# A change to a kernel

A Trainium2 kernel in raw Bass. Each change is traced through the code before it is run; then its result is given, and at the end why.

## The inputs

From the reference program:

~~~python
kernel_name = 'mk_macaron_d2_jaxref_r8_6a3c23'
~~~

The reference program's inputs, by name, type and shape:

~~~text
L0_attn_hidden_states: float32 [1, 1024, 512]
L0_attn_Wq: float32 [512, 4096]
L0_attn_bq: float32 [4096]
L0_attn_Wk: float32 [512, 4096]
L0_attn_bk: float32 [4096]
L0_attn_Wv: float32 [512, 4096]
L0_attn_bv: float32 [4096]
L0_attn_Wo: float32 [4096, 512]
L0_attn_bo: float32 [512]
L0_attn_gq: float32 [4096]
L0_attn_gk: float32 [4096]
L0_ffn_w12: float32 [1024, 512]
L0_ffn_b12: float32 [1024]
L0_ffn_w3: float32 [512, 512]
L0_ffn_b3: float32 [512]
L1_attn_Wq: float32 [4096, 512]
L1_attn_bq: float32 [4096]
L1_attn_Wk: float32 [1024, 512]
L1_attn_bk: float32 [1024]
L1_attn_Wv: float32 [1024, 512]
L1_attn_bv: float32 [1024]
L1_attn_Wo: float32 [512, 4096]
L1_attn_M: float32 [8, 128, 128]
L1_attn_z: float32 [8, 128]
L1_ffn_w_gate: float32 [1376, 512]
L1_ffn_w_up: float32 [1376, 512]
L1_ffn_w_down: float32 [512, 1376]
~~~

## The kernel

This version passes the check below. Parts that the changes do not touch are left out, as marked.

~~~python
from contextlib import ExitStack
import concourse.bass as bass
from concourse import mybir
F32 = mybir.dt.float32
F32R = mybir.dt.float32r
ALU = mybir.AluOpType
ACT = mybir.ActivationFunctionType
AX = mybir.AxisListType
P = 128
TOK = 1024
DM = 512
NT = TOK // P
KB = DM // P
HALF = 512
NH = TOK // HALF
# ... lines 16 to 20 left out
HEADS = 32
HD = 128
INNER = HEADS * HD
GROUP = HALF // HD
NGROUPS = HEADS // GROUP
# ... lines 26 to 31 left out
KVH = 8
# ... lines 33 to 36 left out
LINE = 32
def whole(n):
    return (n + LINE - 1) // LINE * LINE
def wait(eng, sem, value):
    if isinstance(value, int) and value <= 0:
        return
    eng.wait_ge(sem, value)
class Core:
    def __init__(self, nc, ctx):
# ... lines 46 to 48 left out
        self.cols_in = ctx.enter_context(nc.semaphore("cols_in"))
        self.x = ctx.enter_context(nc.sbuf_tensor("x", [P, NT, DM], F32))
        self.ident = ctx.enter_context(nc.sbuf_tensor("ident", [P, P], F32))
        self.ln = LayerNormBuffers(nc, ctx)
        self.half = self.ln.small[:, 5 * NT:5 * NT + 1]
        self.first = Chunk(nc, ctx, "first")
        self.second_raw = ctx.enter_context(nc.sbuf_tensor("second_raw", [P, CHUNK], F32))
        self.ps = [ctx.enter_context(nc.psum_tensor(f"ps{i}", [P, 2 * HALF], F32)) for i in range(4)]
# ... lines 57 to 64 stand in the diff
        s = self.sem_ctx.enter_context(self.nc.semaphore(name))
        self.sems.append(s)
        return s
    def open_block(self, ctx):
        nc = self.nc
# ... lines 70 to 77 left out
        block = ctx.enter_context(nc.Block())
        @block.gpsimd
        def _(pool):
            for a, b in zip(starts, ends):
                nc.gpsimd.sem_clear(range(a, b))
        return block
    def bank(self, b):
        return self.ps[b // 2][:, (b % 2) * HALF:(b % 2 + 1) * HALF]
class Chunk:
    def __init__(self, nc, ctx, name, n=CHUNK, raw=None):
        self.raw = raw or ctx.enter_context(nc.sbuf_tensor(f"{name}_raw", [P, n], F32))
        self.hi = ctx.enter_context(nc.sbuf_tensor(f"{name}_hi", [P, n], F32R))
        self.lo = ctx.enter_context(nc.sbuf_tensor(f"{name}_lo", [P, n], F32R))
    def parts(self, c, n=P):
        return self.hi[:, c:c + n], self.lo[:, c:c + n]
class Prefetch:
    def __init__(self, core, ctx, tag, following):
        self.nc, self.first, self.second_raw = core.nc, core.first, core.second_raw
        self.src, self.second = following[0], following[1] if len(following) > 1 else None
        self.n = self.src.shape[-1]
        self.s_second = core.semaphore(f"{tag}_second_in")
        self.s_in, self.s_hi, self.s_lo = (core.semaphore(f"{tag}_first_{n}") for n in ("in", "hi", "lo"))
    def load(self, sp):
        sp.dma_start(self.first.raw[:, :self.n], self.src).then_inc(self.s_in, 16)
        if self.second is not None:
            sp.dma_start(self.second_raw[:, :self.n], self.second).then_inc(self.s_second, 16)
            sp.wait_ge(self.s_second, 16)
# ... lines 105 to 108 left out
    def low(self, eng, engine):
        eng.wait_ge(self.s_hi, 1)
        engine.tensor_tensor(self.first.lo[:, :self.n], self.first.raw[:, :self.n],
                                     self.first.hi[:, :self.n], ALU.subtract).then_inc(self.s_lo, 1)
class LayerNormBuffers:
    def __init__(self, nc, ctx):
        def sb(name, shape, dt=F32):
            return ctx.enter_context(nc.sbuf_tensor(f"ln_{name}", shape, dt))
# ... lines 117 to 121 left out
        self.hi = sb("xT_hi", [P, KB, TOK], F32R)
        self.lo = sb("xT_lo", [P, KB, TOK], F32R)
class LayerNorm:
    STEPS = NT + 3
    def __init__(self, core, ctx, tag, banks, prefetch, ahead, ahead_at=NT):
        self.ahead_at = ahead_at
        self.prefetch, self.first_products = prefetch, ahead(core)
        self.core, self.nc, self.banks, b = core, core.nc, banks, core.ln
        self.stats, self.meanvar, self.var, self.sd, self.r0, self.corr, self.rstd, self.xn, self.hi, self.lo = (
            b.stats, b.meanvar, b.var, b.sd, b.r0, b.corr, b.rstd, b.xn, b.hi, b.lo)
        def sem(name):
            return core.semaphore(f"{tag}_ln_{name}")
# ... lines 134 to 153 left out
    def normalise(self, v, k):
        nc = self.nc
        t = k - 2
        if 0 <= t < NT:
            v.wait_ge(self.s_rstd, t + 1)
            wait(v, self.s_T, t - 1)
            nc.vector.tensor_scalar(self.xn[:, t % 2, :], self.core.x[:, t, :], self.meanvar[:, t, 0:1],
                                    self.rstd[:, t:t + 1], ALU.subtract, ALU.mult).then_inc(self.s_xn, 1)
        for t in [k - 3] if k < NT else {NT + 1: [NT - 3], NT + 2: [NT - 2, NT - 1]}.get(k, []):
            if t >= 0:
                v.wait_ge(self.s_hi, t + 1)
                nc.vector.tensor_tensor(self.lo[:, :, t * P:(t + 1) * P], self._psum(t),
                                        self.hi[:, :, t * P:(t + 1) * P], ALU.subtract).then_inc(self.s_lo, 1)
# ... lines 167 to 175 left out
    def newton(self, pool, k):
        nc = self.nc
        t = k - 1
        if 0 <= t < NT:
            c = slice(t, t + 1)
            pool.wait_ge(self.s_r0, t + 1)
            nc.gpsimd.tensor_tensor(self.corr[:, c], self.var[:, c], self.r0[:, c], ALU.mult).then_inc(self.s_corr, 1)
# ... lines 183 to 248 left out
def setup_block(core, ins, following, ahead):
    nc = core.nc
    with ExitStack() as ctx:
# ... lines 252 to 254 left out
        ln = LayerNorm(core, ctx, "setup", (6, 7), prefetch, ahead)
        block = core.open_block(ctx)
        @block.sync
        def _(sp):
            for t in range(NT):
                sp.dma_start(core.x[:, t, :], ins["x"][t * P:(t + 1) * P, :]).then_inc(loaded[t], 16)
# ... lines 261 to 291 left out
def ffn0_block(core, ins, tag, following, ahead):
    nc = core.nc
    x, xT = core.x, core.ln
    with ExitStack() as ctx:
        def sb(name, shape, dt=F32):
            return ctx.enter_context(nc.sbuf_tensor(f"{tag}_{name}", shape, dt))
        def sem(name):
            return core.semaphore(f"{tag}_{name}")
        prefetch = Prefetch(core, ctx, tag, following)
        ln = LayerNorm(core, ctx, tag, (6, 7), prefetch, ahead)
# ... lines 302 to 322 left out
        def _(sp):
            sp.dma_start(b12, ins["b12T"]).then_inc(bias_in, 16)
            sp.dma_start(b3[:], ins["b3"].partition_broadcast(P)).then_inc(b3_in, 16)
            for b in range(2, MB0):
                wait(sp, w_lo_done, b - 2)
                sp.dma_start(w[b % 2].raw[:], ins["w12"][b]).then_inc(w_in[b % 2], 16)
                if b == 2:
                    sp.dma_start(w3[:], ins["w3T"]).then_inc(w3_in, 16)
# ... lines 331 to 334 left out
        def _(pool):
            pool.wait_ge(b3_in, 16)
            nc.gpsimd.tensor_tensor(b3[:], b3[:], core.half.broadcast_to([P, DM]), ALU.mult).then_inc(biased, 1)
            pool.wait_ge(biased, 1)
            for u, (mb, th) in enumerate(units):
                nc.gpsimd.tensor_tensor(x[:, u, :], x[:, u, :], b3[:], ALU.add).then_inc(biased, 1)
# ... lines 341 to 350 left out
        def _(v):
            for u, (mb, th) in enumerate(units):
                x1, x2 = core.bank(2 * (u % 2)), core.bank(2 * (u % 2) + 1)
                if th == 0 and mb + 1 < MB0:
                    v.wait_ge(w_hi_done, mb + 1)
                    nxt = w[(mb + 1) % 2]
                    nc.vector.tensor_tensor(nxt.lo[:], nxt.raw[:], nxt.hi[:], ALU.subtract).then_inc(w_lo_done, 1)
# ... lines 358 to 370 left out
            for k in range(ln.STEPS):
                ln.vector_first(v, k)
                if k < NT:
                    v.wait_ge(down_done, k + 1)
                    v.wait_ge(biased, k + 2)
                    nc.vector.scalar_tensor_tensor(out=x[:, k, :], in0=core.bank(4 + k % 2), scalar=0.5,
                                                   in1=x[:, k, :], op0=ALU.mult, op1=ALU.add).then_inc(added, 1)
# ... lines 378 to 380 left out
        def _(act):
            def w_split(b):
                wait(act, w_in[b % 2], 16 * (b // 2))
                wait(act, up_done, NH * (b - 1) - 1)
                nc.scalar.activation(w[b % 2].hi[:], w[b % 2].raw[:], ACT.Copy).then_inc(w_hi_done, 1)
            def split(u):
                mb, th = units[u]
                act.wait_ge(h_done, u + 1)
                nc.scalar.activation(h_hi[:, mb, tok(th)], h[:, u % 2, :], ACT.Copy).then_inc(h_hi_done, 1)
            for u, (mb, th) in enumerate(units):
# ... lines 391 to 398 left out
                nc.scalar.activation(sig[:, u % 2, :], core.bank(2 * (u % 2)), ACT.Sigmoid,
                                     bias=b12[:, mb:mb + 1]).then_inc(sig_done, 1)
                if th == 0:
                    act.wait_ge(w3_in, 16)
                    nc.scalar.activation(w3_hi[:, mb, :], w3[:, mb, :], ACT.Copy).then_inc(w3_hi_done, 1)
# ... lines 404 to 409 left out
        def _(pe):
# ... lines 411 to 428 left out
            for k in range(ln.STEPS):
                if k < NT:
                    pe.wait_ge(h_lo_done, NH * (MB0 - 1) + k * P // HALF + 1)
# ... lines 432 to 434 left out
def qkv_block(core, ins, scratch):
    nc = core.nc
    with ExitStack() as ctx:
        def sb(name, shape, dt=F32):
            return ctx.enter_context(nc.sbuf_tensor(f"qkv_{name}", shape, dt))
        def sem(name):
            return core.semaphore(f"qkv_{name}")
        Q, K, V = range(3)
        UNITS = 8
        xT = core.ln
        w = [sb(f"w{t}", [P, KB, HALF]) for t in range(3)]
# ... lines 446 to 463 stand in the diff
        k_in, q_in, bo_in, bv_in = sem("k_in"), sem("q_in"), sem("bo_in"), sem("bv_in")
        kn_done, k0_hi_done = sem("kn_done"), sem("k0_hi_done")
# ... lines 466 to 472 stand in the diff
                body(g)
# ... lines 474 to 479 stand in the diff
                wait(sp, w_hi_done, (g - 1) * 3 + t + 1)
                wait(sp, w_lo_done, (g - 1) * 3 + t + 1)
                sp.dma_start(w[t][:], weights[t][bass.ds(g, 1)].rearrange("a p k n -> p (a k) n"))\
                    .then_inc(w_in[t], 16)
            load(0, Q)
            sp.dma_start(bo[:], ins["bo"].partition_broadcast(P)).then_inc(bo_in, 16)
# ... lines 486 to 518 stand in the diff
                act.wait_ge(w_in[t], (g + 1) * 16)
# ... lines 520 to 525 stand in the diff
                    if t < V:
                        split(n + 1, t + 1, g)
                    elif not is_last(g):
                        split(n + 1, Q, g + 1)
                    for u in range(UNITS):
# ... lines 531 to 539 stand in the diff
            act.wait_ge(kn_done, 1)
            nc.scalar.activation(core.first.hi[:], core.kn[:], ACT.Copy).then_inc(k0_hi_done, 1)
        @block.vector
        def _(v):
            def split(n, t):
                v.wait_ge(w_hi_done, n + 1)
                nc.vector.tensor_tensor(w_lo[t][:], w[t][:], w_hi[t][:], ALU.subtract).then_inc(w_lo_done, 1)
            def factors():
                v.wait_ge(sums_done, 1)
                nc.vector.tensor_scalar(ms, core.bank(6)[:, 0:2 * NT].rearrange("p (a t) -> p a t", a=2),
                                        1.0 / INNER, RMS_EPS, ALU.mult, ALU.add).then_inc(ms_done, 1)
# ... lines 551 to 553 left out
                nc.vector.tensor_tensor(corr, ms, r0, ALU.mult).then_inc(rs_done, 1)
                v.wait_ge(rs_done, 2)
                nc.vector.tensor_tensor(corr, corr, r0, ALU.mult).then_inc(rs_done, 1)
                v.wait_ge(rs_done, 3)
                nc.vector.tensor_scalar(corr, corr, -0.5, 1.5, ALU.mult, ALU.add).then_inc(rs_done, 1)
                v.wait_ge(rs_done, 4)
                nc.vector.tensor_tensor(rs, r0, corr, ALU.mult).then_inc(rs_done, 1)
                v.wait_ge(rs_done, 5)
                nc.vector.tensor_scalar(core.rms[:, TOK:TOK + NT], rs[:, 0, :], float(HD) ** -0.5, None,
                                        ALU.mult).then_inc(rms_done, 1)
                nc.vector.tensor_tensor(diag[:], core.ident[:].unsqueeze(1).broadcast_to([P, NT, P]),
                                        rs[:, 1, :].unsqueeze(2).broadcast_to([P, NT, P]), ALU.mult)\
# ... lines 566 to 572 stand in the diff
                    if t < V or not is_last(g):
# ... lines 574 to 588 stand in the diff
                            v.wait_ge(spread_done, 1)
# ... lines 590 to 598 stand in the diff
            nc.gpsimd.memset(ones[:], 1.0)
            for t in (Q, K):
                nc.gpsimd.memset(acc[t][:], 0.0).then_inc(acc_done, 1)
            pool.wait_ge(acc_done, 2)
            pool.wait_ge(bo_in, 16)
            for t in range(NT):
                nc.gpsimd.tensor_tensor(core.x[:, t, :], core.x[:, t, :], bo[:], ALU.add)
            def body(g):
                for t in (Q, K):
                    for u in range(UNITS):
                        m = g * 16 + t * UNITS + u
                        pool.wait_ge(sq_done, m + 1)
                        pool.wait_ge(acc_done, m + 2)
                        part = acc[t][:, (u % 2) * HALF:(u % 2 + 1) * HALF]
                        nc.gpsimd.tensor_tensor(part, part, sq[:, u % 2, :], ALU.add).then_inc(acc_done, 1)
# ... lines 614 to 617 left out
        def _(pe):
            def sums():
                pe.wait_ge(acc_done, 2 + NGROUPS * 16)
# ... lines 621 to 625 left out
            def spread():
                pe.wait_ge(diag_done, 1)
                for th in range(NH):
                    last = nc.tensor.matmul(core.bank(4 + th), ones[:], diag[:, 4 * th:4 * th + 4, :],
                                            start=True, stop=True)
                last.then_inc(spread_done, 1)
            def body(g):
                for t in (Q, K, V):
                    n = g * 3 + t
                    start = isinstance(g, int) and g == 0 and t == Q
                    if not start:
                        pe.wait_ge(w_lo_done, n + 1)
                    for u in range(UNITS):
                        if start and u == FIRST * NH:
                            pe.wait_ge(w_lo_done, 1)
# ... lines 641 to 646 stand in the diff
                                     for k in range(KB)]
                        else:
                            c = slice(u // 2 * HD, (u // 2 + 1) * HD)
                            s = slice((u % 2) * HALF, (u % 2 + 1) * HALF)
                            pairs = [((w_hi[t][:, k, c], w_lo[t][:, k, c]) if not start or u >= FIRST * NH
                                      else core.first.parts((k * FIRST + u // NH) * HD),
                                      (xT.hi[:, k, s], xT.lo[:, k, s])) for k in range(KB)]
                        product(nc, core.bank(u % 4), pairs).then_inc(proj_done, 2 if start and u == NH - 1 else 1)
                        if is_last(g) and t == V and u == AT_SUMS:
                            sums()
                        if is_last(g) and t == V and u == AT_SPREAD:
                            spread()
            groups(pe, body)
def attention_block(core, ins, scratch, following, ahead):
    nc = core.nc
    x = core.x
    T_LAG, PV_LAG, OUT_LAG, WO_LAG = 2, 6, 10, 12
    BODY = 2 * NT
    STEPS = HEADS * NT
    with ExitStack() as ctx:
        def sb(name, shape, dt=F32):
            return ctx.enter_context(nc.sbuf_tensor(f"at_{name}", shape, dt))
        def sem(name):
# ... lines 670 to 680 stand in the diff
        probs = [sb(f"probs{i}", [P, TOK]) for i in range(4)]
# ... lines 682 to 691 stand in the diff
        s_pv, s_y_hi, s_y_lo = sem("pv_done"), sem("y_hi_done"), sem("y_lo_done")
        s_wo, s_added = sem("wo_done"), sem("added")
        prefetch = Prefetch(core, ctx, "at", following)
# ... lines 695 to 701 stand in the diff
        def steps(eng, step):
            for l in range(BODY):
                step(0, l)
            with eng.Fori(1, STEPS // BODY - 1) as i:
                for l in range(BODY):
# ... lines 707 to 715 left out
        def final(i, l):
            k = BODY * i + l - WO_LAG - (HEADS - 1) * NT if isinstance(i, int) else -1
# ... lines 718 to 720 left out
            return (BODY // 4 * i + (l - lag) // 4), (m // 4) % 2, m // NT, m % 4
        def next_head(i, l):
            h = 2 * i + l // NT + 1
            return h, (l // NT + 1) % 2, not isinstance(h, int) or h < HEADS
        @block.sync
# ... lines 726 to 759 stand in the diff
                    v_part(h, hp)
                if l == 0 and isinstance(i, int) and i == 0:
                    v_part(0, 0)
                if l % NT == 5 and exists(i, l):
                    hh, par = 2 * i + l // NT, l // NT
                    part_lo(o2[par][1][:], o_raw[:], o2[par][0][:], o_lo, hh + 1, o_hi)
# ... lines 766 to 773 left out
        def _(act):
            def k_split(h, hp):
                wait(act, kn_done, h)
                wait(act, s_scores, (h - 1) * NT)
                nc.scalar.activation(k2[hp][0], kn[:], ACT.Copy).then_inc(k_hi, 1)
# ... lines 779 to 785 stand in the diff
                if l % 4 == OUT_LAG % 4 and exists(i, l, OUT_LAG):
                    J, jp, _, _ = lagging(i, l, OUT_LAG)
                    act.wait_ge(s_pv, J + 1)
                    wait(act, s_wo, 4 * (J - 1))
                    nc.scalar.activation(y2[jp][0][:], core.bank(PV_BANK), ACT.Copy).then_inc(s_y_hi, 1)
                if exists(i, l, T_LAG):
                    q = p - T_LAG
                    J, jp, _, w = lagging(i, l, T_LAG)
                    for b in range(2):
# ... lines 795 to 797 left out
                        nc.scalar.activation(
                            pT2[jp][0][:, 4 * b:4 * b + 4, w * P:(w + 1) * P],
                            T_BANKS[:, b * HALF:(b + 1) * HALF].rearrange("p (k n) -> p k n", k=4),
                            ACT.Copy).then_inc(s_pT_hi, 1)
                if exists(i, l):
                    act.wait_ge(s_bias, p + 1)
                    wait(act, s_T, 2 * (p - 4) + 2)
                    nc.scalar.activation(probs[l % 4][:], scores(l)[:], ACT.Exp, bias=nbias[:, l % 4:l % 4 + 1],
                                         scale=rq[:, l % NT:l % NT + 1], accum_out=sums[:, l % 4:l % 4 + 1])\
                        .then_inc(s_exp, 1)
                h, hp, there = next_head(i, l)
                if l % NT == 1 and there:
                    k_split(h, hp)
                if l % NT == 7 and there:
                    v_part(h, hp)
                if l == 0 and isinstance(i, int) and i == 0:
                    v_part(0, 0)
                if l % NT == 5 and exists(i, l):
                    hh, par = 2 * i + l // NT, l // NT
                    act.wait_ge(o_in, (hh + 1) * 16)
                    wait(act, s_wo, (hh - 1) * NT)
                    nc.scalar.activation(o2[par][0][:], o_raw[:], ACT.Copy).then_inc(o_hi, 1)
                if last_heads(i) and l == 12:
                    prefetch.high(act)
                if final(i, l) is not None:
                    ln.scalar(act, final(i, l))
            steps(act, step)
            for k in range(NT, ln.STEPS):
# ... lines 826 to 847 stand in the diff
                    J, jp, _, _ = lagging(i, l, OUT_LAG)
                    v.wait_ge(s_y_hi, J + 1)
                    nc.vector.tensor_tensor(y2[jp][1][:], core.bank(PV_BANK), y2[jp][0][:], ALU.subtract)\
                        .then_inc(s_y_lo, 1)
                if exists(i, l):
                    v.wait_ge(s_scores, p + 1)
                    nc.vector.reduce_max(maxes[:, l % 4:l % 4 + 1], scores(l)[:], AX.X).then_inc(s_max, 1)
                    v.wait_ge(s_max, p + 1)
                    nc.vector.tensor_scalar(nbias[:, l % 4:l % 4 + 1], maxes[:, l % 4:l % 4 + 1],
                                            rq[:, l % NT:l % NT + 1], -1.0, ALU.mult, ALU.mult).then_inc(s_bias, 1)
                if exists(i, l, T_LAG):
                    q = p - T_LAG
                    _, jp, _, w = lagging(i, l, T_LAG)
                    for b in range(2):
                        v.wait_ge(s_pT_hi, 2 * q + b + 1)
                        out = (slice(None), slice(4 * b, 4 * b + 4), slice(w * P, (w + 1) * P))
                        nc.vector.tensor_tensor(
                            pT2[jp][1][out], T_BANKS[:, b * HALF:(b + 1) * HALF].rearrange("p (k n) -> p k n", k=4),
                            pT2[jp][0][out], ALU.subtract).then_inc(s_pT_lo, 1)
# ... lines 867 to 869 left out
                if exists(i, l, WO_LAG):
# ... lines 871 to 875 left out
                    v.wait_ge(s_rsum, p - WO_LAG + 1)
                    wait(v, s_added, p - WO_LAG)
                    nc.vector.scalar_tensor_tensor(out=x[:, tile, :], in0=core.bank(WO_BANK), scalar=rsums[:, c:c + 1],
                                                   in1=x[:, tile, :], op0=ALU.mult, op1=ALU.add)\
                        .then_inc(s_added, 1)
# ... lines 881 to 893 stand in the diff
                ln.vector(v, k)
        @block.tensor
        def _(pe):
            def step(i, l):
                p = BODY * i + l
                if exists(i, l):
                    qt, hp = l % NT, l // NT
                    (qh, ql), (kh, kl) = q2[hp], k2[hp]
                    if isinstance(i, int) and 2 * i + hp == 0:
                        kh, kl = core.first.hi, core.first.lo
                    elif qt == 0:
# ... lines 905 to 912 stand in the diff
                        m = slice(n * HALF, (n + 1) * HALF)
                        last = product(nc, scores(l)[:, m], [((qh[:, s], ql[:, s]), (kh[:, m], kl[:, m]))])
                    last.then_inc(s_scores, 1)
                if exists(i, l, T_LAG):
# ... lines 917 to 924 left out
                if exists(i, l, WO_LAG):
                    J, jp, hp, w = lagging(i, l, WO_LAG)
                    if w == 0:
                        pe.wait_ge(s_y_lo, J + 1)
                        if jp == 0:
                            pe.wait_ge(o_lo, 2 * i + (l - WO_LAG) // NT + 1)
                    wait(pe, s_added, p - WO_LAG)
                    s = slice(w * P, (w + 1) * P)
                    product(nc, core.bank(WO_BANK), [((y2[jp][0][:, s], y2[jp][1][:, s]),
                                                      (o2[hp][0][:], o2[hp][1][:]))]).then_inc(s_wo, 1)
                if exists(i, l, PV_LAG):
                    J, jp, hp, c = lagging(i, l, PV_LAG)
                    if c == 0:
                        pe.wait_ge(s_pT_lo, 8 * J + 8)
                        wait(pe, s_y_lo, J)
                        if jp == 0:
                            pe.wait_ge(v_lo, 2 * i + (l - PV_LAG) // NT + 1)
# ... lines 942 to 956 left out
class Truncation:
    def __init__(self, core, ctx, tag):
        self.nc = nc = core.nc
        def sb(name):
            return ctx.enter_context(nc.sbuf_tensor(f"{tag}_{name}", [P, 2, HALF], F32))
        def sem(name):
            return core.semaphore(f"{tag}_{name}")
# ... lines 964 to 972 left out
    def magnitude(self, act, n, scale=1.0):
# ... lines 974 to 993 left out
    def signed(self, engine, eng, n, out):
# ... lines 995 to 997 left out
        engine.tensor_tensor(out, self.near[:, s, :], self.sign[:, s, :], ALU.mult).then_inc(self.s_out, 1)
def ffn1_block(core, ins, tag, following=None, ahead=None, out=None):
    nc = core.nc
    x, xT = core.x, core.ln
    with ExitStack() as ctx:
        def sb(name, shape, dt=F32):
            return ctx.enter_context(nc.sbuf_tensor(f"{tag}_{name}", shape, dt))
        def sem(name):
            return core.semaphore(f"{tag}_{name}")
        prefetch = Prefetch(core, ctx, tag, following) if out is None else None
        ln = LayerNorm(core, ctx, tag, (4, 5), prefetch, ahead, NT - 1) if out is None else None
# ... lines 1009 to 1022 left out
        down_done, added, stored = sem("down_done"), sem("added"), sem("stored")
# ... lines 1024 to 1030 left out
        def _(sp):
            for b in range(IB):
                if b >= 2:
                    wait(sp, w_lo_done, b - 2)
                    sp.dma_start(w[b % 2].raw[:], ins["wgu"][b]).then_inc(w_in[b % 2], 16)
                wait(sp, wd_lo_done, b - 1)
                sp.dma_start(wd[b % 2][:], ins["wdT"][b]).then_inc(wd_in[b % 2], 16)
# ... lines 1038 to 1041 left out
            else:
                for t in range(NT):
                    sp.wait_ge(added, t + 1)
                    sp.dma_start(out[t * P:(t + 1) * P, :], x[:, t, :]).then_inc(stored, 16)
                sp.wait_ge(stored, 16 * NT)
# ... lines 1047 to 1068 left out
        def _(act):
            def w_split(b):
                wait(act, w_in[b % 2], 16 * (b // 2))
                wait(act, up_done, NH * (b - 1) - 1)
                nc.scalar.activation(w[b % 2].hi[:], w[b % 2].raw[:], ACT.Copy).then_inc(w_hi_done, 1)
            for n in range(UP_UNITS + 1):
                if n < UP_UNITS:
                    b, th = n // NH, n % NH
                    if th == 0:
# ... lines 1078 to 1080 left out
                        nc.scalar.activation(wd_hi[:, b, :], wd[b % 2][:], ACT.Copy).then_inc(wd_hi_done, 1)
# ... lines 1082 to 1097 left out
        def _(v):
# ... lines 1099 to 1102 left out
            for n in range(UP_UNITS + 1):
                if n < UP_UNITS:
# ... lines 1105 to 1108 left out
                    nc.vector.scalar_tensor_tensor(out=silu[:, n % 2, :], in0=up_bank(n, 0),
                                                   scalar=1.0 / QSCALE, in1=sig[:, n % 2, :],
                                                   op0=ALU.mult, op1=ALU.mult).then_inc(silu_done, 1)
                    v.wait_ge(silu_done, n + 1)
                    wait(v, tr.s_sign, n - 1)
                    nc.vector.tensor_tensor(tr.clipped[:, n % 2, :], up_bank(n, 1),
                                            silu[:, n % 2, :], ALU.mult).then_inc(prod_done, 1)
# ... lines 1116 to 1119 left out
            def add(t):
                v.wait_ge(tr.s_out, UP_UNITS + t + 1)
                nc.vector.scalar_tensor_tensor(out=x[:, t, :], in0=q8[:, t % 2, :], scalar=0.5, in1=x[:, t, :],
                                               op0=ALU.mult, op1=ALU.add).then_inc(added, 1)
# ... lines 1124 to 1143 left out
        def _(pe):
# ... lines 1145 to 1163 left out
            for k in range(NT + AFTER):
                if k < NT:
                    wait(pe, tr.s_clip, UP_UNITS + k - 1)
                    pe.wait_ge(tr.s_out, NH * (IB - 1) + k * P // HALF + 1)
# ... lines 1168 to 1170 left out
def retrieval_block(core, ins, following, ahead):
    nc = core.nc
    x, xT = core.x, core.ln
    with ExitStack() as ctx:
        def sb(name, shape, dt=F32):
            return ctx.enter_context(nc.sbuf_tensor(f"rt_{name}", shape, dt))
        def sem(name):
            return core.semaphore(f"rt_{name}")
        prefetch = Prefetch(core, ctx, "rt", following)
        ln = LayerNorm(core, ctx, "rt", (6, 7), prefetch, ahead)
# ... lines 1181 to 1184 left out
        bq = sb("bq", [P, LINE])
# ... lines 1186 to 1205 left out
        UNITS = KVH * NH
# ... lines 1207 to 1214 left out
        def _(sp):
            sp.dma_start(bq[:, 0:KVH], ins["bq1T"]).then_inc(bq_in, 16)
            for h in range(KVH):
# ... lines 1218 to 1221 left out
                if h + 2 < KVH:
                    wait(sp, w_lo_done, h)
                    sp.dma_start(raws[h % 2][:, :HEADW], ins["heads"][h + 2]).then_inc(w_in[h % 2], 16)
# ... lines 1225 to 1228 left out
        def _(pool):
# ... lines 1230 to 1235 left out
            for n in range(UNITS):
# ... lines 1237 to 1242 left out
                nc.gpsimd.tensor_tensor(two[:, 0, :], two[:, 0, :], two[:, 1, :], ALU.add).then_inc(wo_pairs, 1)
# ... lines 1244 to 1249 left out
        def _(act):
# ... lines 1251 to 1257 left out
            for n in range(UNITS + LAG + 1):
# ... lines 1259 to 1270 left out
                if n < UNITS:
                    act.wait_ge(sig_done, n + 1)
                    wait(act, nd_done, n - 1)
                    nc.scalar.activation(sig_hi[:, n % 2, :], sig[:, n % 2, :], ACT.Copy).then_inc(sig_hi_done, 1)
                if n % NH == 1 and n > 1:
                    act.wait_ge(wo_summed, n // NH)
                    nc.scalar.activation(wo_hi[:, n // NH - 1, :], wo_sum(n // NH - 1), ACT.Copy).then_inc(wo_hi_done, 1)
# ... lines 1278 to 1283 left out
        def _(v):
            v.wait_ge(bq_in, 16)
            for n in range(UNITS + LAG + 1):
                h, th = n // NH, n % NH
                if n < UNITS:
                    wait(v, q_done, n)
                    wait(v, sig_lo_done, n - 1)
                    nc.vector.tensor_scalar(sig[:, n % 2, :], core.bank(n % 2), bq[:, h:h + 1], 0.0,
                                            ALU.add, ALU.min).then_inc(neg_done, 1)
# ... lines 1293 to 1312 left out
                if m >= 0:
                    v.wait_ge(ret_hi_done, m + 1)
                    nc.vector.tensor_tensor(ret_lo[:, m // NH, tok(m)], core.bank(6 + m % 2),
                                            ret_hi[:, m // NH, tok(m)], ALU.subtract).then_inc(ret_lo_done, 1)
# ... lines 1317 to 1320 left out
                if th == 0 and 1 <= h <= KVH:
                    v.wait_ge(wo_pairs, NH * h)
                    nc.vector.tensor_tensor(wo_sum(h - 1), wo[2 * (h - 1) % WO_RING][:, 0, :], wo_sum(h - 1),
                                            ALU.add).then_inc(wo_summed, 1)
# ... lines 1325 to 1333 left out
        def _(pe):
# ... lines 1335 to 1369 left out
            pe.wait_ge(er_done, UNITS)
            project(0, ready)
            num_den(UNITS - 2)
            back(UNITS - 3)
            project(1, ready)
            num_den(UNITS - 1)
            back(UNITS - 2)
            pe.wait_ge(wo_lo_done, KVH)
            for k in range(ln.STEPS):
                if k < NT:
                    pe.wait_ge(ret_lo_done, UNITS - NH + k * P // HALF + 1)
                    wait(pe, added, k - 1)
                    project(k, rest if k < 2 else ready + rest).then_inc(y_done, 1)
                if k == 0:
# ... lines 1384 to 1390 stand in the diff
    with ExitStack() as ctx:
        core = Core(nc, ctx)
        wq_first = ins["Wq_first"].rearrange("p k n -> p (k n)")
        setup_block(core, ins, following=(ins["w12"][0], ins["w12"][1]), ahead=ffn0_first)
        ffn0_block(core, ins, "f0a", following=(wq_first,), ahead=qkv_first)
        with ExitStack() as attention:
            core.open_attention(attention)
            qkv_block(core, ins, scratch)
            attention_block(core, ins, scratch, following=(ins["w12"][0], ins["w12"][1]), ahead=ffn0_first)
        ffn0_block(core, ins, "f0b", following=(ins["wgu"][0], ins["wgu"][1]), ahead=ffn1_first)
        ffn1_block(core, ins, "f1a", following=(ins["heads"][0], ins["heads"][1]), ahead=retrieval_first)
        retrieval_block(core, ins, following=(ins["wgu"][0], ins["wgu"][1]), ahead=ffn1_first)
        ffn1_block(core, ins, "f1b", out=out)
def kernel(**inputs):
# ... lines 1405 to 1413 left out
    def cols(b):
# ... lines 1415 to 1440 left out
    ins = {n: nc.dram_tensor(f"in_{n}", v.shape, mybir.dt.from_np(v.dtype), kind="ExternalInput").ap()
# ... lines 1442 to 1446 left out
~~~

## The check

Each version is built for the chip and then run in the instruction-level simulator with its race detector on. The run must end, and the outputs must be finite and agree with the reference within bounds. A version can fail by a data race, a semaphore race, a deadlock, NaN or inf, wrong values, a read of memory that it has not written, or a refusal by the build. The simulator fills memory that was never written with NaN and refuses most reads of bytes that still belong to an earlier tile.

## Change 1, to the kernel above

~~~diff
--- before.py
+++ after.py
@@ -57,8 +57,8 @@
     def open_attention(self, ctx):
         nc = self.nc
         self.rms = ctx.enter_context(nc.sbuf_tensor("rms", [P, TOK + whole(NT)], F32))
-        self.k_raw, self.q_raw, self.kn = (ctx.enter_context(nc.sbuf_tensor(n, [P, TOK], F32))
-                                           for n in ("k_raw", "q_raw", "kn"))
+        self.k_raw, self.kn = (ctx.enter_context(nc.sbuf_tensor(n, [P, TOK], F32)) for n in ("k_raw", "kn"))
+        self.q0 = tuple(ctx.enter_context(nc.sbuf_tensor(n, [P, TOK], F32R)) for n in ("q0_hi", "q0_lo"))
         self.cols = {n: ctx.enter_context(nc.sbuf_tensor(f"col_{n}", [P, HEADS], F32))
                      for n in ("bq", "bk", "gq", "gk")}
     def semaphore(self, name):
@@ -446,18 +446,21 @@
         w_hi = [sb(f"w{t}_hi", [P, KB, HALF], F32R) for t in range(3)]
         w_lo = [sb(f"w{t}_lo", [P, KB, HALF], F32R) for t in range(3)]
         res = [sb(f"res{i}", [P, HALF]) for i in range(4)]
+        q_hi = [sb(f"q_hi{i}", [P, HALF], F32R) for i in range(4)]
+        q_lo = [sb(f"q_lo{i}", [P, HALF], F32R) for i in range(4)]
         sq = sb("sq", [P, 2, HALF])
         acc = [sb(f"acc{t}", [P, TOK]) for t in (Q, K)]
         ones = sb("ones", [P, P])
         bo = sb("bo", [P, DM])
-        bv = sb("bv", [P, INNER])
+        bv = sb("bv", [P, HALF])
         ms, sd, r0, corr, rs = (sb(n, [P, whole(2 * NT)])[:, 0:2 * NT].rearrange("p (a t) -> p a t", a=2)
                                 for n in ("ms", "sd", "r0", "corr", "rs"))
         diag = sb("diag", [P, NT, P])
         w_in = [sem(f"w_in{t}") for t in range(3)]
         w_hi_done, w_lo_done, proj_done, res_done = (sem(n) for n in
                                                      ("w_hi_done", "w_lo_done", "proj_done", "res_done"))
-        stored = [sem(f"stored{i}") for i in range(4)]
+        stored, q_stored = ([sem(f"{n}{i}") for i in range(4)] for n in ("stored", "q_stored"))
+        gain_done, q_hi_done, q_lo_done = sem("gain_done"), sem("q_hi_done"), sem("q_lo_done")
         sq_done, acc_done, sums_done, ms_done, sd_done, rs_done, diag_done, spread_done, rms_done = (
             sem(n) for n in ("sq_done", "acc_done", "sums_done", "ms_done", "sd_done", "rs_done", "diag_done",
                              "spread_done", "rms_done"))
@@ -466,7 +469,7 @@
         AT_SUMS, AT_SPREAD = 1, 3
         block = core.open_block(ctx)
         weights = [ins["Wq"], ins["Wk"], ins["Wv"]]
-        bias = [core.cols["bq"], core.cols["bk"]]
+        bias, gain = [core.cols["bq"], core.cols["bk"]], core.cols["gq"]
         def groups(eng, body):
             body(0)
             with eng.Fori(1, NGROUPS - 1) as g:
@@ -474,6 +477,8 @@
             body(NGROUPS - 1)
         def is_last(g):
             return isinstance(g, int) and g == NGROUPS - 1
+        def squares(g, t, u):
+            return g * 16 + max(min(t * UNITS + u - 3, 16), 0)
         @block.sync
         def _(sp):
             def load(g, t):
@@ -486,33 +491,41 @@
             for n in core.cols:
                 sp.dma_start(core.cols[n][:], ins[n]).then_inc(core.cols_in, 16)
             load(0, K)
-            sp.dma_start(bv[:], ins["bv"].partition_broadcast(P)).then_inc(bv_in, 16)
             def body(g):
                 for t in (Q, K, V):
                     if t == Q:
                         load(g, V)
+                        sp.dma_start(bv[:], ins["bv"][bass.ds(g * HALF, HALF)].partition_broadcast(P)).then_inc(bv_in, 16)
                     elif not is_last(g):
                         load(g + 1, t - 1)
                     elif t == V:
                         for i in range(4):
-                            sp.wait_ge(stored[i], 6 * 16)
+                            sp.wait_ge(stored[i], 4 * 16)
+                            sp.wait_ge(q_stored[i], 2 * 32)
                         sp.dma_start(core.k_raw[:], scratch["k"][0]).then_inc(k_in, 16)
-                        sp.dma_start(core.q_raw[:], scratch["q"][0]).then_inc(q_in, 16)
+                        for part, n in zip(core.q0, ("q_hi", "q_lo")):
+                            sp.dma_start(part[:].bitcast(F32), scratch[n][0]).then_inc(q_in, 16)
                     for u in range(UNITS):
+                        def halves(n):
+                            return scratch[n][bass.ds(g * GROUP + u // 2, 1), :, (u % 2) * HALF:(u % 2 + 1) * HALF]\
+                                .rearrange("a p n -> p (a n)")
+                        if t == Q:
+                            sp.wait_ge(q_lo_done, g * UNITS + u + 1)
+                            sp.dma_start(halves("q_hi"), q_hi[u % 4][:].bitcast(F32)).then_inc(q_stored[u % 4], 16)
+                            sp.dma_start(halves("q_lo"), q_lo[u % 4][:].bitcast(F32)).then_inc(q_stored[u % 4], 16)
+                            continue
                         sp.wait_ge(res_done, g * 24 + t * UNITS + u + 1)
                         if t == V:
-                            dst = scratch["v"][bass.ds(g * GROUP, GROUP), :, u, :].rearrange("h p d -> p h d")
-                            src = res[u % 4][:].rearrange("p (h d) -> p h d", h=GROUP)
+                            sp.dma_start(scratch["v"][bass.ds(g * GROUP, GROUP), :, u, :].rearrange("h p d -> p h d"),
+                                         res[u % 4][:].rearrange("p (h d) -> p h d", h=GROUP))\
+                                .then_inc(stored[u % 4], 16)
                         else:
-                            dst = scratch["qk"[t]][bass.ds(g * GROUP + u // 2, 1), :,
-                                                   (u % 2) * HALF:(u % 2 + 1) * HALF]\
-                                .rearrange("a p n -> p (a n)")
-                            src = res[u % 4][:]
-                        sp.dma_start(dst, src).then_inc(stored[u % 4], 16)
+                            sp.dma_start(halves("k"), res[u % 4][:]).then_inc(stored[u % 4], 16)
             groups(sp, body)
             for i in range(4):
-                sp.wait_ge(stored[i], NGROUPS * 6 * 16)
-            sp.wait_ge(q_in, 16)
+                sp.wait_ge(stored[i], NGROUPS * 4 * 16)
+                sp.wait_ge(q_stored[i], NGROUPS * 2 * 32)
+            sp.wait_ge(q_in, 32)
         @block.scalar
         def _(act):
             def split(n, t, g):
@@ -520,6 +533,7 @@
                 wait(act, proj_done, (n - 2) * UNITS - 1)
                 nc.scalar.activation(w_hi[t][:], w[t][:], ACT.Copy).then_inc(w_hi_done, 1)
             split(0, Q, 0)
+            act.wait_ge(core.cols_in, 16 * len(core.cols))
             def body(g):
                 for t in (Q, K, V):
                     n = g * 3 + t
@@ -531,9 +545,14 @@
                         if t == V:
                             continue
                         m = g * 16 + t * UNITS + u
-                        act.wait_ge(res_done, n * UNITS + u + 1)
+                        wait(act, proj_done, n * UNITS + u)
                         wait(act, acc_done, m + 2 - 1)
-                        nc.scalar.activation(sq[:, u % 2, :], res[u % 4][:], ACT.Square).then_inc(sq_done, 1)
+                        nc.scalar.activation(sq[:, u % 2, :], core.bank(u % 4), ACT.Square,
+                                             bias=bias[t][:, bass.ds(g * GROUP + u // 2, 1)]).then_inc(sq_done, 1)
+                        if t == Q:
+                            act.wait_ge(res_done, n * UNITS + u + 1)
+                            wait(act, q_stored[u % 4], (g * 2 + u // 4) * 32)
+                            nc.scalar.activation(q_hi[u % 4][:], res[u % 4][:], ACT.Copy).then_inc(q_hi_done, 1)
             groups(act, body)
             act.wait_ge(ms_done, 1)
             nc.scalar.activation(sd, ms, ACT.Sqrt).then_inc(sd_done, 1)
@@ -566,7 +585,12 @@
                     .then_inc(diag_done, 1)
             split(0, Q)
             v.wait_ge(core.cols_in, 16 * len(core.cols))
-            v.wait_ge(bv_in, 16)
+            nc.vector.tensor_tensor(gain[:], gain[:], core.cols["gk"][:], ALU.mult).then_inc(gain_done, 1)
+            v.wait_ge(gain_done, 1)
+            def q_low(g, u):
+                v.wait_ge(q_hi_done, g * UNITS + u + 1)
+                nc.vector.tensor_tensor(q_lo[u % 4][:], res[u % 4][:], q_hi[u % 4][:], ALU.subtract)\
+                    .then_inc(q_lo_done, 1)
             def body(g):
                 for t in (Q, K, V):
                     n = g * 3 + t
@@ -574,15 +598,23 @@
                         split(n + 1, (t + 1) % 3)
                     for u in range(UNITS):
                         wait(v, proj_done, n * UNITS + u)
-                        wait(v, stored[u % 4], (g * 6 + t * 2 + u // 4) * 16)
-                        wait(v, sq_done, g * 16 + max(min(t * UNITS + u - 3, 16), 0))
+                        if t != Q or u < 4:
+                            wait(v, stored[u % 4], (g * 4 + max(t * 2 - 2 + u // 4, 0)) * 16)
+                        col = bass.ds(g * GROUP + u // 2, 1)
                         if t == V:
-                            nc.vector.tensor_tensor(res[u % 4][:], core.bank(u % 4), bv[:, bass.ds(g * HALF, HALF)],
-                                                    ALU.add).then_inc(res_done, 1)
+                            if u == 0:
+                                v.wait_ge(bv_in, (g + 1) * 16)
+                            nc.vector.tensor_tensor(res[u % 4][:], core.bank(u % 4), bv[:], ALU.add).then_inc(res_done, 1)
+                        elif t == K:
+                            nc.vector.tensor_scalar(res[u % 4][:], core.bank(u % 4), bias[t][:, col], None, ALU.add)\
+                                .then_inc(res_done, 1)
+                            if u == 0:
+                                q_low(g, UNITS - 1)
                         else:
-                            nc.vector.tensor_scalar(res[u % 4][:], core.bank(u % 4),
-                                                    bias[t][:, bass.ds(g * GROUP + u // 2, 1)], None, ALU.add)\
-                                .then_inc(res_done, 1)
+                            nc.vector.tensor_scalar(res[u % 4][:], core.bank(u % 4), bias[t][:, col], gain[:, col],
+                                                    ALU.add, ALU.mult).then_inc(res_done, 1)
+                            if u >= 1:
+                                q_low(g, u - 1)
                         if is_last(g) and t == V and u == AT_SUMS + 1:
                             factors()
                         if is_last(g) and t == V and u == AT_SPREAD + 1:
@@ -590,9 +622,8 @@
                             nc.vector.tensor_copy(core.rms[:, 0:TOK], core.ps[2][:]).then_inc(rms_done, 1)
                             v.wait_ge(k_in, 16)
                             v.wait_ge(rms_done, 2)
-                            nc.vector.scalar_tensor_tensor(out=core.kn[:], in0=core.k_raw[:],
-                                                           scalar=core.cols["gk"][:, 0:1], in1=core.rms[:, 0:TOK],
-                                                           op0=ALU.mult, op1=ALU.mult).then_inc(kn_done, 1)
+                            nc.vector.tensor_tensor(core.kn[:], core.k_raw[:], core.rms[:, 0:TOK], ALU.mult)\
+                                .then_inc(kn_done, 1)
             groups(v, body)
         @block.gpsimd
         def _(pool):
@@ -641,6 +672,7 @@
                         if start and u in (0, NH):
                             continue
                         wait(pe, res_done, n * UNITS + u - 3)
+                        wait(pe, sq_done, squares(g, t, u))
                         if t == V:
                             s = slice(u * P, (u + 1) * P)
                             pairs = [((xT.hi[:, k, s], xT.lo[:, k, s]), (w_hi[t][:, k, :], w_lo[t][:, k, :]))
@@ -670,11 +702,13 @@
             return core.semaphore(f"at_{name}")
         def pair(name, shape):
             return [(sb(f"{name}{i}_hi", shape, F32R), sb(f"{name}{i}_lo", shape, F32R)) for i in range(2)]
-        k_raw, q_raw, v_raw = core.k_raw, core.q_raw, sb("v_raw", [P, NT, HD])
+        k_raw, v_raw = core.k_raw, sb("v_raw", [P, NT, HD])
         o_raw = sb("o_raw", [P, DM])
         kn = core.kn
-        k2, q2 = ([(xT[:, 2 * i, :], xT[:, 2 * i + 1, :]) for i in range(2)] for xT in (core.ln.hi, core.ln.lo))
-        v2 = pair("v", [P, NT, HD])
+        k2 = [(core.ln.hi[:, 2 * i, :], core.ln.hi[:, 2 * i + 1, :]) for i in range(2)]
+        q2 = [tuple(part[:] for part in core.q0), (core.ln.lo[:, 0, :], core.ln.lo[:, 1, :])]
+        v2 = [tuple(core.ln.lo[:, k, :].rearrange("p (t d) -> p t d", d=HD) for k in (2, 3)),
+              tuple(sb(n, [P, NT, HD], F32R)[:] for n in ("v_hi", "v_lo"))]
         o2 = pair("o", [P, DM])
         pT2 = pair("pT", [P, NT, HALF])
         y2 = pair("y", [P, HALF])
@@ -682,10 +716,11 @@
         small = sb("small", [P, whole(3 * 4 + BODY)])
         maxes, nbias, sums = (small[:, 4 * i:4 * i + 4] for i in range(3))
         rsums = small[:, 12:12 + BODY]
-        k_in, q_in, v_in, o_in = (sem(f"{n}_in") for n in ("k", "q", "v", "o"))
+        k_in, v_in, o_in = (sem(f"{n}_in") for n in ("k", "v", "o"))
+        q_in = [sem(f"q{i}_in") for i in range(2)]
         kn_done = sem("kn_done")
-        k_hi, k_lo, q_hi, q_lo, v_hi, v_lo, o_hi, o_lo = (
-            sem(f"{n}_done") for n in ("k_hi", "k_lo", "q_hi", "q_lo", "v_hi", "v_lo", "o_hi", "o_lo"))
+        k_hi, k_lo, v_hi, v_lo, o_hi, o_lo = (
+            sem(f"{n}_done") for n in ("k_hi", "k_lo", "v_hi", "v_lo", "o_hi", "o_lo"))
         s_scores, s_max, s_bias, s_exp, s_rsum = (
             sem(n) for n in ("scores_done", "max_done", "bias_done", "exp_done", "rsum_done"))
         s_T, s_pT_hi, s_pT_lo = sem("transposed"), sem("pT_hi_done"), sem("pT_lo_done")
@@ -695,7 +730,6 @@
         ln = LayerNorm(core, ctx, "at", (2, 3), prefetch, ahead)
         block = core.open_block(ctx)
         rk, rq = core.rms[:, 0:TOK], core.rms[:, TOK:TOK + NT]
-        gq, gk = core.cols["gq"], core.cols["gk"]
         T_BANKS, PV_BANK, WO_BANK = core.ps[2], 6, 7
         def scores(l):
             return core.ps[l % 2]
@@ -726,34 +760,42 @@
         def _(sp):
             def load(dst, src, h, arrived):
                 sp.dma_start(dst, src[bass.ds(h, 1)].rearrange("a p n -> p (a n)")).then_inc(arrived, 16)
-            def head(h):
+            def head(h, hp):
                 if not isinstance(h, int) or h >= 1:
                     wait(sp, kn_done, h - 1)
                     load(k_raw[:], scratch["k"], h, k_in)
-                    wait(sp, q_lo, h)
-                    load(q_raw[:], scratch["q"], h, q_in)
+                    wait(sp, s_scores, (h - 1) * NT)
+                    for part, n in zip(q2[hp], ("q_hi", "q_lo")):
+                        load(part.bitcast(F32), scratch[n], h, q_in[hp])
                 wait(sp, v_lo, h)
                 wait(sp, v_hi, h)
                 load(v_raw[:].rearrange("p t d -> p (t d)"), scratch["v_flat"], h, v_in)
                 wait(sp, o_lo, h)
                 wait(sp, o_hi, h)
                 load(o_raw[:], ins["Wo"], h, o_in)
-            head(0)
-            head(1)
-            with sp.Fori(2, HEADS) as h:
-                head(h)
+            head(0, 0)
+            head(1, 1)
+            with sp.Fori(1, HEADS // 2) as i:
+                for hp in range(2):
+                    head(2 * i + hp, hp)
             prefetch.load(sp)
         @block.gpsimd
         def _(pool):
             def part_lo(dst, a, b, done, count, arrived):
                 pool.wait_ge(arrived, count)
                 nc.gpsimd.tensor_tensor(dst, a, b, ALU.subtract).then_inc(done, 1)
+            def k_norm(h):
+                pool.wait_ge(k_in, h * 16)
+                wait(pool, k_hi, h - 1)
+                nc.gpsimd.tensor_tensor(kn[:], k_raw[:], rk, ALU.mult).then_inc(kn_done, 1)
             def k_part(h, hp):
                 part_lo(k2[hp][1], kn[:], k2[hp][0], k_lo, h, k_hi)
             def v_part(h, hp):
-                part_lo(v2[hp][1][:], v_raw[:], v2[hp][0][:], v_lo, h + 1, v_hi)
+                part_lo(v2[hp][1], v_raw[:], v2[hp][0], v_lo, h + 1, v_hi)
             def step(i, l):
                 h, hp, there = next_head(i, l)
+                if l % NT == 0 and there:
+                    k_norm(h)
                 if l % NT == 1 and there:
                     k_part(h, hp)
                 if l % NT == 7 and there:
@@ -779,7 +821,7 @@
             def v_part(h, hp):
                 act.wait_ge(v_in, (h + 1) * 16)
                 wait(act, s_pv, 2 * h - 2)
-                nc.scalar.activation(v2[hp][0][:], v_raw[:], ACT.Copy).then_inc(v_hi, 1)
+                nc.scalar.activation(v2[hp][0], v_raw[:], ACT.Copy).then_inc(v_hi, 1)
             nc.scalar.preload_act_table(ACT.Exp)
             def step(i, l):
                 p = BODY * i + l
@@ -826,22 +868,6 @@
                 ln.scalar(act, k)
         @block.vector
         def _(v):
-            def k_part(h):
-                v.wait_ge(k_in, h * 16)
-                wait(v, k_lo, h - 1)
-                nc.vector.scalar_tensor_tensor(out=kn[:], in0=k_raw[:], scalar=gk[:, bass.ds(h, 1)], in1=rk,
-                                               op0=ALU.mult, op1=ALU.mult).then_inc(kn_done, 1)
-            def q_high(h, hp):
-                wait(v, q_in, h * 16)
-                wait(v, s_scores, (h - 1) * NT)
-                nc.vector.tensor_scalar(q2[hp][0], q_raw[:], gq[:, bass.ds(h, 1)], None, ALU.mult)\
-                    .then_inc(q_hi, 1)
-            def q_low(h, hp):
-                v.wait_ge(q_hi, h + 1)
-                nc.vector.scalar_tensor_tensor(out=q2[hp][1], in0=q_raw[:], scalar=gq[:, bass.ds(h, 1)],
-                                               in1=q2[hp][0], op0=ALU.mult, op1=ALU.subtract).then_inc(q_lo, 1)
-            q_high(0, 0)
-            q_low(0, 0)
             def step(i, l):
                 p = BODY * i + l
                 if l % 4 == OUT_LAG % 4 and exists(i, l, OUT_LAG):
@@ -881,13 +907,6 @@
                     if final(i, l) is not None:
                         v.wait_ge(s_added, STEPS - NT + final(i, l) + 1)
                         ln.vector(v, final(i, l))
-                h, hp, there = next_head(i, l)
-                if l % NT == 0 and there:
-                    k_part(h)
-                if l % NT == 3 and there:
-                    q_high(h, hp)
-                if l % NT == 4 and there:
-                    q_low(h, hp)
             steps(v, step)
             for k in range(NT, ln.STEPS):
                 ln.vector_first(v, k)
@@ -905,8 +924,7 @@
                         pe.wait_ge(k_hi, 2 * i + hp)
                         pe.wait_ge(k_lo, 2 * i + hp)
                     if qt == 0:
-                        pe.wait_ge(q_hi, 2 * i + hp + 1)
-                        pe.wait_ge(q_lo, 2 * i + hp + 1)
+                        wait(pe, q_in[hp], 32 * (i + hp))
                     wait(pe, s_exp, p - 1)
                     s = slice(qt * P, (qt + 1) * P)
                     for n in range(NH):
@@ -1384,7 +1402,7 @@
                     back(UNITS - 1)
                 ln.tensor(pe, k)
 def macaron(nc, ins, out):
-    scratch = {n: nc.dram_tensor(f"scratch_{n}", [HEADS, P, TOK], F32).ap() for n in "qk"}
+    scratch = {n: nc.dram_tensor(f"scratch_{n}", [HEADS, P, TOK], F32).ap() for n in ("k", "q_hi", "q_lo")}
     v = nc.dram_tensor("scratch_v", [HEADS, P, NT, HD], F32).ap()
     scratch["v"] = v
     scratch["v_flat"] = v.rearrange("h p t d -> h p (t d)")
~~~

### Trace

1. The hunks in order.
- `open_attention`: `q_raw` becomes `core.q0`, two F32R tensors.
- qkv buffers: `q_hi`, `q_lo` (4 slots each) added; `bv` cut to [P, HALF]; new semaphores `q_stored`, `gain_done`, `q_hi_done`, `q_lo_done`.
- `gain` and `squares` added.
- qkv sync: `bv` loaded per group, Q halves stored, head 0 fetched to `q0`.
- qkv scalar: Square reads `core.bank(u % 4)` with a bias; `q_hi` copies added.
- qkv vector: gain product, `q_low`, new `stored` counts, plain `kn` product.
- qkv tensor: a `sq_done` wait.
- Attention: `q2`, `v2` re-homed; `q_in` split in two; Q loaded by DMA; `k_norm` on gpsimd; vector helpers removed; PE waits on `q_in[hp]`.
- `macaron`: scratch for `q_hi`, `q_lo`.

2. Space in qkv, which grows by 16 + 4 - 14 = 6 KiB. CHUNK is 1024, since `core.first.hi[:]` receives `kn[:]`.
- Core: x 16384, ident 512, xT hi/lo 32768, xn 4096, first 12288, second 4096, total 70144.
- Attention-wide: rms 4224, k_raw and kn 8192, q0 8192, cols 512, total 21120.
- qkv: weights 73728, res 8192, q parts 16384, sq 4096, acc 8192, ones 512, bo 2048, bv 2048, five small 640, diag 4096, total 119936.
- Sum 211200. The Trainium skill (SBUF) gives about 208 KiB, leaving about 1,600. The LayerNorm small buffers are left out; a few [P, NT]-sized arrays fit in that.

3. `bv` has one slot. Can group g+1's load overwrite it while group g reads? SP, before the load, has passed `sp.wait_ge(res_done, g * 24 + t * UNITS + u + 1)` for V, u=7, which is (g+1)*24, so every V add is over. Vector waits `bv_in` at (g+1)*16, with one load in flight. Closed.

4. `res` slots. Q u=4 rewrites res[0]; `q_low(g, 0)` at u=1 waited for `q_hi_done`, so ACT's read is over, and the vector's own read was issued earlier. K u=3 rewrites res[3] after `q_low(g, 7)` at K u=0. The store counts are K g*4 and g*4+1, V g*4+2 and g*4+3, next Q u<4 (g+1)*4; per group each slot has two K stores and two V stores. Q values are not stored from `res`, so Q u>=4 needs none. Closed.

5. `q_hi`/`q_lo` slots: ACT waits `q_stored[u % 4]` at (g*2 + u//4)*32. Both DMAs of each earlier use add 16, so the wait is for the full sum. Vector's `q_lo` write follows through `q_hi_done`. At the end each slot reaches NGROUPS*64. Closed.

6. Can the new Q chain hang? Vector: res(u), then q_low(u-1). ACT: Square(u), then q_hi(u) after res_done. SP needs q_lo(7), issued after K's res(0). K unit 0 needs weights loaded before this group's Q phase, and V's load precedes SP's Q waits. ACT's V split follows q_hi(7), which needs Q's res(7) and the `q_stored` count of unit 3's stores. No cycle.

7. PE reuse of a bank: `wait(pe, sq_done, squares(g, t, u))`. Unit j = t*8+u reuses the bank of j-4, needing j-3 squares: Q u=4 gives 1, K u=0 gives 5, V u=0 gives 13, V u=3 gives 16. Together with `res_done`, both readers are done before the write. Closed.

8. The two readers of that bank against each other. Vector: `wait(v, proj_done, n * UNITS + u)`, then `tensor_scalar(res[u % 4][:], core.bank(u % 4), ...)`. Scalar: `wait(act, proj_done, n * UNITS + u)`, `wait(act, acc_done, m + 2 - 1)`, then Square on `core.bank(u % 4)`. Does anything order Square(u) and res(u)?
- First trip, g=0, Q, u=0: proj_done wait is 0, acc_done wait 1. Vector waits on its splits, `cols_in`, `gain_done`; scalar on its splits and `cols_in`. No edge runs either way between the two reads of bank 0.
- Q u=3: both wait proj_done 3. Vector may read bank 3 after q_low(1), needing q_hi(1); ACT may read it after q_hi(2), needing res(2). Neither waits on the other's access to unit 3.
- K, g=1, u=5: n=4, both wait proj_done 37. Scalar's acc_done wait concerns older squares; vector's `stored` wait concerns older stores.
- Last K trip, g=7, u=7: the same pair on bank 3.
The replaced line `act.wait_ge(res_done, n * UNITS + u + 1)` stood before the Square, which then read SBUF. The new `res_done` wait, for Q only, comes after the Square. The Trainium skill (PSUM) states that any two different engines on one bank and quadrant at once collide, ScalarE read with VectorE read included, and asks for semaphores by bank. Both cover all 128 partitions. This stays open as a bank conflict; a detector counting only conflicts with a write would not report it.

9. Gains: `gain` is gq*gk, ready at `gain_done`. The Square uses q plus bias without gain, as the RMS needs; K is not scaled. Scores keep gq*gk once. Values agree.

10. Head 0: in the last group SP waits stored 64 and q_stored 64, all of group 0, then fills `k_raw` and `q0`, and waits `q_in` 32 before the block ends. PE's first attention wait is 32*0. Head 1 waits 32 on `q_in[1]`, head 2 32 on `q_in[0]`, head 3 64 on `q_in[1]`. Each matches its load count.

11. Q reload: `wait(sp, s_scores, (h - 1) * NT)` frees heads up to h-2; head 2 waits 8. `k_norm(h)` waits `k_in` h*16 and `k_hi` h-1; its own earlier `k_lo` read is on the same engine and the same partitions. `k_raw` is refilled after kn_done h-1. GpSimd operands are all SBUF. Closed.

12. `q2[1]` and `v2[0]` live in `ln.lo`. Final LayerNorm begins at p=260 and writes `lo` from k=3, p=263, after s_added for step 248, whose product PE issued after the last scores (p=255) and head 30's PV. Matmuls complete in program order, so those reads are over. Closed.

13. The DMAs use `bitcast(F32)` on the SBUF side, and the scratch is F32, so no cast is asked of SP's queue. Legal by the Trainium skill's rule on casts (DMA).

14. Counts, slots, addresses and values close. The one access pair without order is ScalarE's Square against VectorE's bias instruction on each Q and K bank, met from the first group. The forecast is a PSUM bank conflict, with doubt because both accesses are reads; failing that report, the version would pass.

Verdict before the run: it fails with a data race (chance of passing: 44 in 100).

### Result

The version failed with a data race.

~~~text
PsumBankConflict: PSUM bank conflict (core 0): DVE READ(ps0) and the earlier Activation READ(ps0) both use PSUM bank 0, partitions 0-31, and nothing orders them: the earlier instruction is Activation instruction #60 and engine DVE is only synchronized with Activation instructions through #59.
Prior Instruction I-1521 : ACT Activation wait:S[qkv_acc_done]>=1 out=[dt.float32@qkv_sq_set:[[1024, 128], [1, 512]]] in=[dt.float32@ps0_set:[[1024, 128], [1, 512]], dt.float32@col_bq_set:[[32, 128], [1, 1]], 1, 0] func=ActivationFunctionType.Square  update:S[qkv_sq_done]++1
Current Instruction I-1901 : DVE TensorScalarPtr out=[dt.float32@qkv_res0_set:[[512, 128], [1, 512]]] in=[dt.float32@ps0_set:[[1024, 128], [1, 512]], dt.float32@col_bq_set:[[32, 128], [1, 1]], dt.float32@col_gq_set:[[32, 128], [1, 1]]] op0=AluOpType.add reverse0=False op1=AluOpType.mult reverse1=False apply_transpose=False is_tensor_scalar_addr=False is_scalar_tensor_tensor=False is_tensor_tensor_scan=False negate_second_output=False  update:S[qkv_res_done]++1
~~~

## Trying a fix

Step 8 found this fault. The message is its first case: Activation #60, the Square waiting only for `qkv_acc_done` 1, and the DVE bias instruction, synchronized through Activation #59, both read `ps0` bank 0. A repair must order every pair; the `res_done` wait before Square does so for Q and K.

~~~diff
--- before.py
+++ after.py
@@ -547,9 +547,9 @@
                         m = g * 16 + t * UNITS + u
                         wait(act, proj_done, n * UNITS + u)
+                        act.wait_ge(res_done, n * UNITS + u + 1)
                         wait(act, acc_done, m + 2 - 1)
                         nc.scalar.activation(sq[:, u % 2, :], core.bank(u % 4), ACT.Square,
                                              bias=bias[t][:, bass.ds(g * GROUP + u // 2, 1)]).then_inc(sq_done, 1)
                         if t == Q:
-                            act.wait_ge(res_done, n * UNITS + u + 1)
                             wait(act, q_stored[u % 4], (g * 2 + u // 4) * 32)
                             nc.scalar.activation(q_hi[u % 4][:], res[u % 4][:], ACT.Copy).then_inc(q_hi_done, 1)
~~~

Each Square now follows the bias read of its own unit, and PE's `sq_done` and `res_done` waits still guard reuse. No cycle appears: `res(u)` precedes `q_low(u-1)`, and that needs only `q_hi(u-1)`, which rests on `res(u-1)`. Counts and space are unchanged. The remaining risk is a second fault hidden in the attention block, with its reused buffers and moved `k_norm`. Chance of passing: 86 in 100.

The patched version failed with a data race.

~~~text
RaceCondition: Single-core race (core 0)
WRITE(qkv_res2) without proper synchronization with prior op READ(qkv_res2) which is DVE instruction #126, but this WRITE is only synchronized with DVE instructions through #125.
Prior Instruction I-1955 : DVE TensorTensor wait:S[qkv_q_hi_done]>=7 out=[dt.float32r@qkv_q_lo2_set:[[512, 128], [1, 512]]] in=[dt.float32@qkv_res2_set:[[512, 128], [1, 512]], dt.float32r@qkv_q_hi2_set:[[512, 128], [1, 512]]] op=AluOpType.subtract  update:S[qkv_q_lo_done]++1
[cut]
~~~

### A second try, on top of the first

The PSUM conflict is gone; the second message shows a fault it had hidden. DVE #126 is `q_low(g, 6)`, reading `res[2]` after `wait:S[qkv_q_hi_done]>=7`. The message is cut before the writer, likely K's `tensor_scalar` at u=2. Vector issues Q `res(7)`, #125, then `q_low(6)`, then K `res(0)` and `q_low(7)`. The last waits `q_hi_done` 8, which proves DVE only through #125. Nothing before u=2 proves `q_low(6)`, and nothing before u=3 proves `q_low(7)`, the reader of `res[3]`: PE's `res_done` waits reach only Q, and `stored` waits for g*4. Issue order is not completion. In Q, and at K u=0 and 1, the `q_hi_done` chain reaches the older reads. The shifted `q_low` calls set it off. A repair needs `q_lo_done` at (g+1)*UNITS before u=2; one wait covers both slots.

~~~diff
--- before.py
+++ after.py
@@ -607,4 +607,6 @@
                             nc.vector.tensor_tensor(res[u % 4][:], core.bank(u % 4), bv[:], ALU.add).then_inc(res_done, 1)
                         elif t == K:
+                            if u == 2:
+                                v.wait_ge(q_lo_done, (g + 1) * UNITS)
                             nc.vector.tensor_scalar(res[u % 4][:], core.bank(u % 4), bias[t][:, col], None, ALU.add)\
                                 .then_inc(res_done, 1)
~~~

Eight `q_low` calls per group are issued by K u=0, so the count (g+1)*UNITS is reached without help from later vector work, and no deadlock arises. K u=4 onward follows SP's stores, which wait for `q_lo_done`. In attention, SP's `o_lo` wait before the next `k_raw` load orders `k_norm` after the older `k_part`. Space is unchanged. A further hidden race in attention is the main risk left. Chance of passing: 82 in 100.

The patched version passed the check.

The run confirms that the `q_lo_done` wait and the moved `res_done` wait together pass; it tests neither alone, and the patched version was not run on a chip. Both waits cure the faults. Given up is the freedom of a Square to precede its unit's bias read. At u=2 the count covers `q_low(7)` one unit before u=3 needs it; exact counts of g*UNITS+7 there and (g+1)*UNITS at u=3 would also serve.

## Why change 1 failed

The first rule is the one that step 8 takes from the PSUM page: two different engines must not be in one bank and quadrant at once, reads against reads included. Before the change, `act.wait_ge(res_done, n * UNITS + u + 1)` stood before a Square that read SBUF, so the vector engine was the only reader of these banks.

A second fault lay behind it. The race detector asks that a vector instruction's rewrite of a slot such as `res` have an ordered edge from each older compute or DMA read, even one on the same engine: issuing the read first does not show that it has finished. The run shows this fault in the simulator only; no harm on a chip is shown for it. Before the change the vector engine did not read `res`; its readers were the Square and SP's store, and the vector's `sq_done` and `stored` waits covered both.

A chip would be harmed whenever the two bank reads overlap: the PSUM page measures `PSUM_COLLISION`, status 1004 and wrong data for colliding ScalarE and VectorE reads.

The trace in hindsight. Step 8 decided the first fault rightly, and the result settles the doubt in steps 8 and 14 about a detector that counts only conflicts with a write: this one reports two reads.

Step 4 is false where it closes K's rewrites of `res`. It takes the vector's own read as done because it "was issued earlier" and accepts K u=3 because it comes after `q_low(g, 7)`. Q u=4 is safe by another route: `q_low(2)` waits for `q_hi(2)`, which waits for `res(2)`, issued after `q_low(0)`. K u=2 and u=3 have no such edge. So step 14 is false in saying that the slots close and in calling the bank reads the one pair without order.

Step 11 reaches a sound end but names no semaphore edge from the older `k_part` to `k_norm(h)`. That edge is SP's `o_lo` wait ahead of the `k_raw` load that `k_in` counts.

Step 2 recounts to 211200 bytes with about 1,600 left, but its LayerNorm small buffers rest on left-out lines.

To carry over. When a change makes an engine read or write a PSUM bank and quadrant that another engine also uses, check for a semaphore edge between the two accesses: waiting on the same producer count orders neither, and on trn2 even two reads of one bank and quadrant collide when they overlap. When it also adds a reader of a reused slot, trace a wait or an explicit drain between that read and each rewrite, even on one engine.
